# A change to a kernel

A Trainium2 kernel in raw Bass. Each change is traced through the code before it is run; then its result is given, and at the end why.

## The inputs

From the reference program:

~~~python
kernel_name = 'mk_decoder_postln_d2_seqx_r4_3867a3'
~~~

The reference program's inputs, by name, type and shape:

~~~text
x: float32 [4, 512, 512]
ctx_512: float32 [4, 512, 128]
L0_attn_Wq: float32 [512, 512]
L0_attn_bq: float32 [512]
L0_attn_Wk: float32 [512, 512]
L0_attn_bk: float32 [512]
L0_attn_Wv: float32 [512, 512]
L0_attn_bv: float32 [512]
L0_attn_Wo: float32 [512, 512]
L0_attn_bo: float32 [512]
L0_ffn_w_gate: float32 [2048, 512]
L0_ffn_w_up: float32 [2048, 512]
L0_ffn_w_down: float32 [512, 2048]
L1_attn_Wq: float32 [512, 512]
L1_attn_bq: float32 [512]
L1_attn_Wk: float32 [512, 512]
L1_attn_bk: float32 [512]
L1_attn_Wv: float32 [512, 512]
L1_attn_bv: float32 [512]
L1_attn_Wo: float32 [512, 512]
L1_attn_bo: float32 [512]
L1_xattn_Wq: float32 [128, 128]
L1_xattn_Wk: float32 [128, 128]
L1_xattn_gamma_raw: float32 []
L1_ffn_router_w: float32 [16, 512]
L1_ffn_router_bias: float32 [16]
L1_ffn_Wu: float32 [16, 512, 256]
L1_ffn_Wg: float32 [16, 512, 256]
L1_ffn_Wd: float32 [16, 256, 512]
L1_ffn_Su: float32 [1, 512, 512]
L1_ffn_Sg: float32 [1, 512, 512]
L1_ffn_Sd: float32 [1, 512, 512]
~~~

## The kernel

This version passes the check below. Parts that the changes do not touch are left out, as marked.

~~~python
import concourse.bass as bass
from concourse import mybir
from contextlib import ExitStack
F32 = mybir.dt.float32
F32R = mybir.dt.float32r
BF16 = mybir.dt.bfloat16
U32 = mybir.dt.uint32
I32 = mybir.dt.int32
ALU = mybir.AluOpType
ACT = mybir.ActivationFunctionType
AX = mybir.AxisListType
P = 128
NB = 4
S = 512
D = 512
NT = S // P
KC = D // P
BANK = 512
# ... lines 19 to 21 left out
class Steps:
    def __init__(self, eng, sem, turn, per):
        self.eng, self.sem, self.turn, self.per, self.n = eng, sem, turn, per, 0
    def __call__(self, inst):
        self.n += 1
        inst.then_inc(self.sem, 1)
        self.eng.wait_ge(self.sem, self.turn * self.per + self.n)
    def done(self):
        assert self.n == self.per, (self.n, self.per)
# ... lines 31 to 33 left out
    def _():
        nc.clear_and_free_semaphores(taken)
        nc.all_engine_barrier()
    def sem(name):
        taken.append(nc.alloc_semaphore(name=f"{tag}_{name}"))
        return taken[-1]
    return sem
RSTD_STEPS = 25
def rstd_steps(nc, stats, mean, var, y, a):
    v = nc.vector
    even, odd = stats[:, :, 0:3], stats[:, :, 3:6]
    yield v.tensor_tensor(mean, even[:, :, 1], odd[:, :, 1], ALU.add)
    yield v.tensor_tensor(a, even[:, :, 1], odd[:, :, 1], ALU.subtract)
    yield v.tensor_tensor(var, even[:, :, 2], odd[:, :, 2], ALU.add)
    yield v.tensor_scalar(mean, mean, 0.5, None, ALU.mult)
    yield v.tensor_tensor(a, a, a, ALU.mult)
    yield v.tensor_scalar(var, var, 1.0 / D, LN_EPS, ALU.mult, ALU.add)
    yield v.scalar_tensor_tensor(out=var, in0=a, scalar=0.25, in1=var, op0=ALU.mult, op1=ALU.add)
    yield v.tensor_scalar(a.bitcast(I32), var.bitcast(I32), 1, None, ALU.logical_shift_right)
    yield v.tensor_scalar(y.bitcast(I32), a.bitcast(I32), -1.0, 1597463007.0, ALU.mult, ALU.add)
    for _ in range(4):
        yield v.tensor_tensor(a, y, y, ALU.mult)
        yield v.tensor_tensor(a, a, var, ALU.mult)
        yield v.tensor_scalar(a, a, -0.5, 1.5, ALU.mult, ALU.add)
        yield v.tensor_tensor(y, y, a, ALU.mult)
# ... lines 59 to 64 stand in the diff
    yield from rstd_steps(nc, t["stats"][:], t["mean"][:], t["var"][:], t["rstd"][:], t["tmp"][:])
def emit_layernorm(nc, step, z, out, t):
    for inst in moment_steps(nc, t, z):
        step(inst)
    for i in range(NT):
        step(nc.vector.tensor_scalar(out[:, i, :], z[:, i, :], t["mean"][:, i:i + 1], t["rstd"][:, i:i + 1],
                                     ALU.subtract, ALU.mult))
LN_STEPS = RSTD_STEPS + 2 * NT
def ln_scratch(sb, tag):
    return dict(stats=sb(f"{tag}_stats", [P, NT, 6], F32), mean=sb(f"{tag}_mean", [P, NT], F32),
                var=sb(f"{tag}_var", [P, NT], F32), rstd=sb(f"{tag}_rstd", [P, NT], F32),
                tmp=sb(f"{tag}_tmp", [P, NT], F32))
def stage_self_attention(nc, tag, X, C, wts, bias_qk, bias_rows, x_src=None):
# ... lines 78 to 80 left out
    GROUPS = NB * G
    SCALE = HD ** -0.5
    MOMENTS = NT + RSTD_STEPS
    pe, ve, ac, gp = nc.tensor, nc.vector, nc.scalar, nc.gpsimd
    ctx = ExitStack()
    with ctx:
        sb = lambda n, s, d: ctx.enter_context(nc.sbuf_tensor(f"{tag}_{n}", s, d))
        ps = lambda n, s: ctx.enter_context(nc.psum_tensor(f"{tag}_{n}", s, F32))
        sem = own_semaphores(nc, ctx, f"{tag}")
# ... lines 90 to 108 left out
        M = [ps(f"M{i}", [P, 2 * BANK]) for i in range(2)]
        T = ps("T", [P, 2 * BANK])
# ... lines 111 to 122 left out
        shifted = sem("shifted")
        residual, moments, applied, tail = sem("residual"), sem("moments"), sem("applied"), sem("tail")
# ... lines 125 to 180 left out
        block = ctx.enter_context(nc.Block())
        @block.sync
        def _(sp):
            if x_src is not None:
                sp.dma_start(X[:, 0, :, :], x_src[:, 0, :, :]).then_inc(x_in, 16)
            sp.dma_start(WS[0], wts[0]).then_inc(w_in[0], 16)
            sp.dma_start(WS[1], wts[1]).then_inc(w_in[1], 16)
            sp.dma_start(BQK[:], bias_qk).then_inc(b_in, 16)
            sp.dma_start(BR[:], bias_rows).then_inc(b_in, 16)
            for w in range(2, 4):
                sp.wait_ge(w_lo, w - 1)
                sp.dma_start(WS[w % 2], wts[w]).then_inc(w_in[w % 2], 16)
            sp.wait_ge(ones_set, 2)
            for n in range(GROUPS):
                stack(sp, n, (0, 2))
                if x_src is not None and 1 <= n < NB:
                    sp.dma_start(X[:, n, :, :], x_src[:, n, :, :]).then_inc(x_in, 16)
        @block.gpsimd
        def _(pool):
# ... lines 200 to 204 left out
            def apply_norm(b):
                pool.wait_ge(residual, NT * (b + 1))
                pool.wait_ge(moments, MOMENTS * (b + 1))
                for i in range(NT):
                    gp.tensor_scalar(X[:, b, i, :], X[:, b, i, :], ln["mean"][:, i:i + 1], ln["rstd"][:, i:i + 1],
                                     ALU.subtract, ALU.mult).then_inc(applied, 1)
# ... lines 211 to 224 left out
        def _(act):
            act.sem_inc(t_free, 2)
            for x in plan:
# ... lines 228 to 231 left out
                elif x[0] == "M" and x[1] == "xt":
                    half = x[2][1]
                    act.wait_ge(m_full, at["xt", x[2]] + 1)
                    ac.activation(XTH[:, 2 * half:2 * half + 2, :].rearrange("p k s -> p (k s)"),
                                  M[at["xt", x[2]] % 2][:], ACT.Identity).then_inc(hi_done, 1)
                elif x[0] == "M" and x[1] == "qk":
# ... lines 238 to 246 left out
                    ac.activation(HL[:, 1, :], src[:, 0:BANK], ACT.Identity, bias=BQK[:, 0, c:c + 1]).then_inc(qk_hi, 1)
                    act.wait_ge(m_full, at["qk", n] + 1)
                    ac.activation(HL[:, 2, :], src[:, BANK:], ACT.Identity, bias=BQK[:, 1, c:c + 1]).then_inc(qk_hi, 1)
                elif x[0] == "M" and x[1] == "mt":
                    n = x[2]
                    act.wait_ge(m_free, drained("mt", n))
                    act.dma_start(QKS[R:R + 1, n % 2, 0, :, :].bitcast(F32).rearrange("p h (i q) -> p (h i) q", i=NT),
                                  mT[:, :].bitcast(F32)).then_inc(shifted, 16)
                elif x[0] == "S":
# ... lines 256 to 260 left out
                    for k in range(2):
                        bank = slice(BANK * k, BANK * (k + 1))
                        act.wait_ge(t_full, 2 * (5 * n + s) + k + 1)
                        ac.activation(PT[:, s, bank], T[:, bank], ACT.Exp, scale=SCALE).then_inc(t_free, 1)
                elif x[0] == "R":
# ... lines 266 to 270 left out
                    ac.activation(ATH[:, g, :], AQ[:], ACT.Identity).then_inc(at_hi, 1)
        @block.vector
        def _(dve):
            dve.sem_inc(m_free, 2)
            pending = iter(())
            def layernorm_moments(b):
                done = MOMENTS * b
                dve.wait_ge(m_free, drained("out", (b, 1)))
                if b >= 1:
                    dve.wait_ge(applied, NT * b)
# ... lines 281 to 362 left out
            step = Steps(dve, tail, 0, NT)
            for i in range(NT):
                step(ve.tensor_scalar(X[:, b, i, :], X[:, b, i, :], ln["mean"][:, i:i + 1], ln["rstd"][:, i:i + 1],
                                      ALU.subtract, ALU.mult))
            step.done()
        @block.tensor
        def _(t):
# ... lines 370 to 378 left out
            for x in plan:
# ... lines 380 to 458 left out
                elif x[0] == "P":
                    n, part = x[1:]
# ... lines 461 to 482 left out
def stage_cross_attention(nc, X, C, A, FW):
# ... lines 484 to 487 left out
    GROUPS = NB * KV
    STEPS_S = 16
    MOMENTS = NT + RSTD_STEPS
# ... lines 491 to 494 left out
    pe, ve, ac, gp = nc.tensor, nc.vector, nc.scalar, nc.gpsimd
    ctx = ExitStack()
    with ctx:
        sb = lambda n, s, d: ctx.enter_context(nc.sbuf_tensor(f"x0_{n}", s, d))
        ps = lambda n, s: ctx.enter_context(nc.psum_tensor(f"x0_{n}", s, F32))
        sem = own_semaphores(nc, ctx, f"x0")
# ... lines 501 to 519 left out
        cut = sb("cut", [P, 2, 3], F32)
        M = [ps(f"M{i}", [P, 2 * BANK]) for i in range(2)]
        T = [ps(f"T{i}", [P, BANK]) for i in range(3)]
# ... lines 523 to 531 left out
        x_out = sem("x_out")
# ... lines 533 to 536 left out
        shifted = sem("shifted")
        norm = sem("norm")
        added, moments, applied = sem("added"), sem("moments"), sem("applied")
# ... lines 540 to 573 left out
        block = ctx.enter_context(nc.Block())
# ... lines 575 to 667 left out
                gp.tensor_scalar(FW["mean"][:], wall[:, 0, :], 1.0 / (D * FF), FEPS, ALU.mult, ALU.max).then_inc(cut_made, 1)
                pool.wait_ge(cut_made, 1)
                for i, factor in enumerate((0.5, -0.5)):
                    gp.tensor_scalar(cut[:, i, :], FW["mean"][:], factor, None, ALU.mult).then_inc(cut_made, 1)
# ... lines 672 to 694 left out
                    gp.tensor_scalar(X[:, b, i, :], Z[b % 2][:, i, :], ln["mean"][:, i:i + 1], ln["rstd"][:, i:i + 1],
                                     ALU.subtract, ALU.mult).then_inc(applied, 1)
# ... lines 697 to 743 left out
        def _(dve):
# ... lines 745 to 748 left out
            step = Steps(dve, norm, 0, GROUPS + 1 + NT)
            delay, pending = 0, iter(())
            def layernorm_moments(b):
                done = MOMENTS * b
# ... lines 753 to 807 left out
                step(ve.tensor_scalar(X[:, b, i, :], z[:, i, :], ln["mean"][:, i:i + 1], ln["rstd"][:, i:i + 1],
                                      ALU.subtract, ALU.mult))
# ... lines 810 to 866 left out
def stage_ffn(nc, X, C, A, FW):
    F = 2048
    FC = F // P
    NTILE = NB * NT
    QB, EPS = 128.0, 1e-5
    CW = F ** -0.5
    pe, ve, ac, gp = nc.tensor, nc.vector, nc.scalar, nc.gpsimd
    ctx = ExitStack()
    with ctx:
        sb = lambda n, s, d: ctx.enter_context(nc.sbuf_tensor(f"ffn_{n}", s, d))
        ps = lambda n, w: ctx.enter_context(nc.psum_tensor(f"ffn_{n}", [P, w], F32))
        sem = own_semaphores(nc, ctx, f"ffn")
        XF = X[:].rearrange("p b i d -> p (b i) d")
# ... lines 880 to 889 left out
        small = lambda n, w: sb(n, [P, w], F32)
# ... lines 891 to 895 left out
        stats = sb("stats", [P, NTILE, 6], F32)
        mean, var, rstd, tmp = (small(n, NTILE) for n in ("mean", "var", "rstd", "tmp"))
# ... lines 898 to 914 left out
        z_done, stat, norm = sem("z_done"), sem("stat"), sem("norm")
# ... lines 916 to 925 left out
        block = ctx.enter_context(nc.Block())
        @block.sync
        def _(sp):
            sp.dma_start(WG[:].rearrange("p k n -> p (k n)"), FW["scratch"][0].rearrange("p q n -> p (q n)")).then_inc(gate_in, 16)
            sp.dma_start(WU[:].rearrange("p k n -> p (k n)"), FW["scratch"][1].rearrange("p q n -> p (q n)")).then_inc(up_in, 16)
            sp.dma_start(SIGN[:], A["signs"].rearrange("p (c n) -> p c n", c=4)[:, 0:2, 0:2 * P]).then_inc(sign_in, 16)
            sp.dma_start(WD[:].rearrange("p c n -> p (c n)"), FW["scratch"][2].rearrange("p q n -> p (q n)")).then_inc(down_in, 16)
        @block.gpsimd
        def _(pool):
            pool.memset(magic[:], MAGIC).then_inc(ones_set, 1)
            pool.wait_ge(prep, PREP)
            for t in range(NTILE):
                pool.wait_ge(xq_done, t)
                gp.tensor_scalar(XQF[:], XF[:, t, :], xscale[:, t:t + 1], MAGIC, ALU.mult, ALU.add).then_inc(xq1, 1)
                pool.wait_ge(xq1, t + 1)
                if t:
                    pool.wait_ge(xt_full, t)
                gp.tensor_scalar(XQ[:], XQF[:], MAGIC, QB - 1, ALU.subtract, ALU.min).then_inc(xq_done, 1)
        @block.scalar
        def _(act):
# ... lines 946 to 960 left out
            def scale(t, v):
                act.wait_ge(quant, QSTEPS * (t + 1))
                ac.activation(Y[:, HALVES[v]], Y[:, HALVES[v]], ACT.Identity, scale=yscale[:, 0:1],
                              bias=magic[:, 0:1]).then_inc(rounded, 1)
            def step(s):
# ... lines 966 to 994 left out
        def _(dve):
# ... lines 996 to 1005 left out
            def lower(t, v):
                dve.wait_ge(th_hi, 2 * t + v + 1)
                cs = slice(8 * v, 8 * v + 8)
                ve.tensor_tensor(ITL[:, cs, :].rearrange("p c n -> p (c n)"), TT[:],
                                 ITH[:, cs, :].bitcast(F32).rearrange("p c n -> p (c n)"), ALU.subtract).then_inc(th_free, 1)
# ... lines 1011 to 1023 left out
            def clip(t, v):
# ... lines 1025 to 1027 left out
                ve.tensor_scalar(YQ[:, HALVES[v]], Y[:, HALVES[v]], MAGIC, QB - 1, ALU.subtract, ALU.min).then_inc(yq_done, 1)
            def step(s):
# ... lines 1030 to 1059 left out
                if projected(s):
                    t = s - 3
                    dve.wait_ge(d_full, t + 1)
                    ve.scalar_tensor_tensor(out=XF[:, t, :], in0=GU[:, 0:BANK], scalar=deq[:, t:t + 1],
                                            in1=XF[:, t, :], op0=ALU.mult, op1=ALU.add).then_inc(d_free, 1)
# ... lines 1065 to 1078 left out
                if projected(s):
                    t = s - 3
                    dve.wait_ge(d_free, t + 1)
                    ve.bn_stats(stats[:, t, :], XF[:, t, :]).then_inc(stat, 1)
            for s in STEPS_F:
                step(s)
            dve.wait_ge(stat, NTILE)
            fin = Steps(dve, norm, 0, RSTD_STEPS + NTILE)
# ... lines 1087 to 1092 left out
        def _(t_):
# ... lines 1094 to 1162 left out
            def step(s):
# ... lines 1164 to 1189 left out
def stage_graph(nc, X, C, A):
    E, TOPK, HALVINGS = 128, 153, 25
    NTILE = NB * NT
    DVE_TILES = 8
    SCALE = 1.0 / (32 ** 0.5 * 4)
    pe, ve, ac, gp = nc.tensor, nc.vector, nc.scalar, nc.gpsimd
    ctx = ExitStack()
    with ctx:
        sb = lambda n, s, d: ctx.enter_context(nc.sbuf_tensor(f"graph_{n}", s, d))
        ps = lambda n, w: ctx.enter_context(nc.psum_tensor(f"graph_{n}", [P, w], F32))
        sem = own_semaphores(nc, ctx, f"graph")
        XF = X[:].rearrange("p b i d -> p (b i) d")
        small = lambda n, w: sb(n, [P, w], F32)
# ... lines 1203 to 1205 left out
        SIM = sb("SIM", [P, NTILE, S], F32)
        SIGM = sb("SIGM", [P, NT, S], F32)
        L = sb("L", [P, NT, S], F32)
        SUM = sb("SUM", [P, NT, S], F32)
        XS = sb("XS", [P, NT, S], F32)
        seen_v = sb("seen_v", [P, DVE_TILES, S], BF16)
        seen_a = sb("seen_a", [P, NTILE - DVE_TILES, S], BF16)
# ... lines 1213 to 1222 stand in the diff
        def _(sp):
            sp.dma_start(CT[:], A["ctxT"].rearrange("b e s -> e b s")).then_inc(q["loaded"], 16)
            sp.dma_start(WQK[:], A["graph_w"]).then_inc(q["loaded"], 16)
            sp.dma_start(graw[:], A["gamma"]).then_inc(q["loaded"], 16)
        @block.tensor
        def _(t):
            t.wait_ge(q["loaded"], 48)
            with t.Fori(0, NB) as b:
# ... lines 1231 to 1243 left out
            with t.Fori(0, NB) as b:
                t.wait_ge(q["masked"], b * NT + NT)
                for v in range(2):
                    t.wait_ge(q["summed"], b * 2 + v)
                    for j in range(2):
                        i = 2 * v + j
                        for m in range(NT):
                            last = pe.transpose(PP[2 * v][:, BANK * j + P * m:BANK * j + P * (m + 1)],
                                                L[:, m, P * i:P * (i + 1)], C["ident"][:])
                    last.then_inc(q["turned"], 1)
        @block.scalar
        def _(act):
            act.wait_ge(q["loaded"], 48)
            ac.activation(gamma[:], graw[:], ACT.Sigmoid).then_inc(q["gam"], 1)
            with act.Fori(0, NB) as b:
# ... lines 1259 to 1261 left out
                for v in range(2):
                    act.wait_ge(q["sim_full"], b * 2 + v + 1)
                    act.sem_inc(q["between"], 1)
                    ac.activation(SIM[:, bass.ds(b * NT + 2 * v, 2), :].rearrange("p i s -> p (i s)"), PP[1 + v][:],
                                  ACT.Copy, scale=SCALE).then_inc(q["sim_taken"], 1)
            with act.Fori(0, HALVINGS) as n:
                act.wait_ge(q["mid_done"], n + 1)
                for t in range(DVE_TILES, NTILE):
                    inst = ac.activation(seen_a[:, t - DVE_TILES, :], SIM[:, t, :], ACT.Sign, scale=-1.0,
# ... lines 1271 to 1285 stand in the diff
            pre = Steps(dve, q["gam2"], 0, 2)
            pre(ve.tensor_scalar(g2[:], gamma[:], -1.0, 2.0, ALU.mult, ALU.add))
            pre(ve.tensor_scalar(gh[:], gamma[:], 0.5, None, ALU.mult))
            with dve.Fori(0, NB) as b:
                r = Steps(dve, q["ranged"], b, 4)
                for v in range(2):
                    dve.wait_ge(q["sim_taken"], b * 2 + v + 1)
                    sim = SIM[:, bass.ds(b * NT + 2 * v, 2), :]
                    r(ve.tensor_reduce(low[:, bass.ds(b * NT + 2 * v, 2)], sim, AX.X, ALU.min))
                    r(ve.tensor_reduce(width[:, bass.ds(b * NT + 2 * v, 2)], sim, AX.X, ALU.max))
            first = Steps(dve, q["spread"], 0, 2)
            first(ve.tensor_tensor(width[:], width[:], low[:], ALU.subtract))
            first(ve.tensor_scalar(width[:], width[:], 0.5, None, ALU.mult))
            with dve.Fori(0, HALVINGS) as n:
                k = Steps(dve, q["halved"], n, 4)
                ve.tensor_tensor(mid[:], low[:], width[:], ALU.add).then_inc(q["mid_done"], 1)
                dve.wait_ge(q["mid_done"], n + 1)
                for t in range(DVE_TILES):
                    inst = ve.tensor_scalar(seen_v[:, t, :], SIM[:, t, :], mid[:, t:t + 1], 0.0, ALU.is_ge, ALU.add,
# ... lines 1305 to 1309 left out
                dve.wait_ge(q["counted_a"], n + 1)
                k(ve.scalar_tensor_tensor(out=take[:, DVE_TILES:], in0=count[:, DVE_TILES:],
                                          scalar=S + 1.5 - 2 * TOPK, in1=width[:, DVE_TILES:],
                                          op0=ALU.is_le, op1=ALU.mult))
# ... lines 1314 to 1329 stand in the diff
                    dve.wait_ge(q["summed"], b * 2 + v + 1)
                    for j in range(2):
                        i = 2 * v + j
                        dve.wait_ge(q["xs"], b * NT + i + 1)
                        ve.scalar_tensor_tensor(out=XF[:, b * NT + i, :], in0=SUM[:, i, :], scalar=gh[:, 0:1],
# ... lines 1335 to 1348 stand in the diff
    with ctx:
        T = {}
        def keep(n, shape, dtype):
            T[n] = ctx.enter_context(nc.sbuf_tensor(f"moe_{n}", shape, dtype))
        keep("share", [P, 2, NTILE], F32)
        keep("slot", [P, 2, NTILE], U32)
        keep("slot_token", [P, SLOT_TILES], U32)
        keep("weight_row", [P, SLOT_TILES], U32)
        dram = lambda n, shape, dt: nc.dram_tensor(f"moe_{n}", shape, dt, kind="Internal").ap()
        T["x_rows"] = dram("x_rows", (NTILE * P, D), F32)
        T["y_rows"] = dram("y_rows", (SLOT_TILES * P, D), F32)
# ... lines 1360 to 1366 stand in the diff
    ctx = ExitStack()
    with ctx:
        sb = lambda n, s, d: ctx.enter_context(nc.sbuf_tensor(f"share_{n}", s, d))
        ps = lambda n, w: ctx.enter_context(nc.psum_tensor(f"share_{n}", [P, w], F32))
        sem = own_semaphores(nc, ctx, f"share")
        XF = X[:].rearrange("p b i d -> p (b i) d")
# ... lines 1373 to 1417 left out
        block = ctx.enter_context(nc.Block())
        @block.sync
        def _(sp):
            sp.dma_start(RW[:], A["router_wT"].rearrange("(k p) e -> p k e", p=P)).then_inc(q["router_in"], 16)
            sp.dma_start(RB[:], A["router_b"]).then_inc(q["router_in"], 16)
            for j in range(2):
                sp.dma_start(RAW[:, j, :], A["experts"][NE + j]).then_inc(q["w_in"], 16)
            sp.dma_start(T["x_rows"].rearrange("(t p) d -> p t d", p=P), XF).then_inc(q["copied"], 16)
            sp.wait_ge(q["made"], 8)
            sp.dma_start(T["table"].rearrange("(p t) o -> p (t o)", p=P), zero[:]).then_inc(q["zeroed"], 16)
            sp.wait_ge(q["copied"], 16)
            sp.wait_ge(q["scattered"], 16 * 2 * NTILE)
            sp.dma_start(T["slot_token"][:], T["table"].rearrange("(p t) o -> p (t o)", p=P)).then_inc(q["table_in"], 16)
            sp.wait_ge(q["table_in"], 16)
        @block.gpsimd
        def _(pool):
            IMP = dict(allow_small_or_imprecise_dtypes=True)
            pool.iota(IOTA[:], pattern=[[0, NTILE], [1, NE]], base=0, channel_multiplier=0, **IMP).then_inc(q["made"], 1)
            pool.iota(token_id[:], pattern=[[P, NTILE]], base=0, channel_multiplier=1).then_inc(q["made"], 1)
            pool.iota(tile_no[:], pattern=[[1, SLOT_TILES]], base=0, channel_multiplier=0, **IMP).then_inc(q["made"], 1)
            pool.iota(row[:], pattern=[[0, 1]], base=0, channel_multiplier=1, **IMP).then_inc(q["made"], 1)
            pool.memset(ones[:], 1.0).then_inc(q["made"], 1)
            pool.memset(first[:], 0.0).then_inc(q["made"], 1)
            pool.memset(zero[:], 0).then_inc(q["made"], 1)
            pool.wait_ge(q["made"], 7)
            pool.affine_select(out=earlier[:], in_=ones[:], compare_op=ALU.is_gt, fill=0.0,
                               base=0, pattern=[[1, P]], channel_multiplier=-1).then_inc(q["made"], 1)
            pool.wait_ge(q["made"], 8)
            pool.wait_ge(q["zeroed"], 16)
            pool.wait_ge(q["routed"], ROUTE)
            for t in range(NTILE):
                for k in range(2):
                    pool.indirect_dma_start(out=T["table"], out_offset=bass.IndirectOffsetOnAxis(place[:, k, t:t + 1], 0),
                                            in_=token_id[:, t:t + 1], in_offset=None).then_inc(q["scattered"], 16)
            pool.wait_ge(q["scattered"], 16 * 2 * NTILE)
        @block.scalar
        def _(act):
            act.sem_inc(q["y_full"], DONE0)
            act.wait_ge(q["router_in"], 32)
            ac.activation(RWH[:], RW[:], ACT.Copy).then_inc(q["router_hi"], 1)
            for n in range(2 * NB):
                b, kk = n // 2, n % 2
                act.wait_ge(q["xt_full"], n + 1)
                ac.activation(XTH[:, 2 * kk:2 * kk + 2, S * b:S * (b + 1)], UG[n % 2][:].rearrange("p (k s) -> p k s", k=2),
                              ACT.Copy).then_inc(q["xt_hi"], 1)
            act.wait_ge(q["routed"], 4)
            ac.activation(EX[:], EX[:], ACT.Exp).then_inc(q["ex_done"], 1)
            act.wait_ge(q["w_in"], 32)
            with act.Fori(0, 2) as j:
                act.wait_ge(q["y_full"], j * (4 * NB) + DONE0)
                act.sem_inc(q["between"], 1)
                ac.activation(WH[:], RAW[:, bass.ds(j, 1), :].rearrange("p o w -> p (o w)"), ACT.Copy).then_inc(q["w_hi"], 1)
                for m in range(NB):
                    for h in range(2):
                        act.wait_ge(q["ug_full"], j * (2 * NB) + 2 * m + h + 1)
                        ac.activation(SU[:, h, :], UG[h][:, 0:BANK], ACT.Silu).then_inc(q["silu_done"], 1)
                    for h in range(2):
                        act.wait_ge(q["ug_free"], j * (2 * NB) + 2 * m + h + 1 + UG0)
                        ac.activation(HH[:, m % 2, h, :], H[:, h, :], ACT.Copy).then_inc(q["h_hi"], 1)
        @block.vector
        def _(dve):
            dve.wait_ge(q["router_hi"], 1)
            ve.tensor_tensor(RWL[:], RW[:], RWH[:].bitcast(F32), ALU.subtract).then_inc(q["router_lo"], 1)
            for n in range(2 * NB):
# ... lines 1482 to 1484 left out
                ve.tensor_tensor(XTL[:, 2 * kk:2 * kk + 2, cs], UG[n % 2][:].rearrange("p (k s) -> p k s", k=2),
                                 XTH[:, 2 * kk:2 * kk + 2, cs].bitcast(F32), ALU.subtract).then_inc(q["xt_lo"], 1)
# ... lines 1487 to 1489 left out
            spread = lambda col: col.to_broadcast([P, NTILE, NE])
# ... lines 1491 to 1538 left out
            dve.sem_inc(q["ug_free"], UG0)
            dve.sem_inc(q["h_lo"], H0)
            dve.sem_inc(q["y_free"], Y0)
            def gather(j, m):
                for i in range(NT):
                    dve.wait_ge(q["y_full"], j * (4 * NB) + 4 * m + i + 1 + DONE0)
                    ve.tensor_tensor(XF[:, m * NT + i, :], Y[i // 2][:, BANK * (i % 2):BANK * (i % 2 + 1)],
                                     XF[:, m * NT + i, :], ALU.add).then_inc(q["y_free"], 1)
            dve.wait_ge(q["copied"], 16)
            with dve.Fori(0, 2) as j:
                dve.wait_ge(q["w_hi"], j + 1)
                ve.tensor_tensor(WL[:], RAW[:, bass.ds(j, 1), :].rearrange("p o w -> p (o w)"), WH[:].bitcast(F32),
                                 ALU.subtract).then_inc(q["w_lo"], 1)
                for m in range(NB):
# ... lines 1553 to 1557 left out
                    for h in range(2):
                        u = 2 * m + h
                        dve.wait_ge(q["h_hi"], j * (2 * NB) + u + 1)
                        ve.tensor_tensor(HL[:, m % 2, h, :], H[:, h, :], HH[:, m % 2, h, :].bitcast(F32),
                                         ALU.subtract).then_inc(q["h_lo"], 1)
# ... lines 1563 to 1625 left out
def run_slots(nc, X, C, A, T, F, SLOT_TILES):
# ... lines 1627 to 1629 left out
    pe, ve, ac, gp = nc.tensor, nc.vector, nc.scalar, nc.gpsimd
    ctx = ExitStack()
    with ctx:
        sb = lambda n, s, d: ctx.enter_context(nc.sbuf_tensor(f"slots_{n}", s, d))
        ps = lambda n, w: ctx.enter_context(nc.psum_tensor(f"slots_{n}", [P, w], F32))
        sem = own_semaphores(nc, ctx, f"slots")
# ... lines 1636 to 1660 left out
        block = ctx.enter_context(nc.Block())
# ... lines 1662 to 1672 left out
        def _(pool):
            def fetch(t, i):
                i = i % RING
                pool.indirect_dma_start(out=XG[i], out_offset=None, in_=T["x_rows"],
                                        in_offset=bass.IndirectOffsetOnAxis(PICK[i][:, 0:1], 0)).then_inc(x_in[i], 16)
                pool.indirect_dma_start(out=RAW[i], out_offset=None, in_=weights,
                                        in_offset=bass.IndirectOffsetOnAxis(PICK[i][:, 1:2], 0)).then_inc(w_in[i], 16)
            def rest(t, i):
                pool.wait_ge(q["up_hi"], 2 * t + 2)
                gp.tensor_tensor(WL[i % 2][:, PARTS[1]], RAW[i % RING][:, PARTS[1]],
                                 WH[i % 2][:, PARTS[1]].bitcast(F32), ALU.subtract).then_inc(q["up_lo_pool"], 1)
# ... lines 1684 to 1687 left out
            def step(t, i):
                if has(t, 0, SLOT_TILES - RING):
                    pool.wait_ge(q["picked"], t + RING)
                    if has(t, 1, SLOT_TILES):
                        if not isinstance(t, int):
                            pool.sem_inc(q["between"], 1)
                        pool.wait_ge(q["down_lo"], t)
                        if not isinstance(t, int):
                            pool.sem_inc(q["between"], 1)
                        pool.wait_ge(q["up_lo_pool"], t)
                    if not isinstance(t, int):
                        pool.sem_inc(q["between"], 1)
                    fetch(t + RING - 1, i + RING - 1)
                if has(t, 0, SLOT_TILES - 2):
                    rest(t + 1, i + 1)
            run(pool, step)
        @block.sync
        def _(sp):
            def step(t, i):
                if has(t, 1, SLOT_TILES):
                    sp.wait_ge(q["y_taken"], t)
                    if not isinstance(t, int):
                        sp.sem_inc(q["between"], 1)
                    n = (i - 1) % RING
                    rows = slice(P * (t - 1), P * t) if isinstance(t, int) else bass.ds((t - 1) * P, P)
                    sp.dma_start(T["y_rows"][rows], YS[n]).then_inc(y_out[n], 16)
            run(sp, step)
            for n in range(RING):
                sp.wait_ge(y_out[n], 16 * TURNS)
        @block.scalar
        def _(act):
            def turned(t, i):
                act.wait_ge(q["xt_full"], t + 1)
                ac.activation(XTH[i % 2], XT[:], ACT.Copy).then_inc(q["x_hi"], 1)
            def up_weights(t, i, turn):
                act.wait_ge(w_in[i % RING], turn * 16 + 16)
                if has(t, 2, SLOT_TILES):
                    act.wait_ge(q["u_full"], t - 1)
                for part in PARTS:
                    ac.activation(WH[i % 2][:, part], RAW[i % RING][:, part], ACT.Copy).then_inc(q["up_hi"], 1)
            up_weights(0, 0, 0)
            turned(0, 0)
            def step(t, i):
                turn = t // RING if isinstance(t, int) else None
                if has(t, 0, SLOT_TILES - 2):
                    if turn is not None:
                        nxt = (t + 1) // RING
                        act.wait_ge(w_in[(i + 1) % RING], nxt * 16 + 16)
                    else:
                        act.wait_ge(w_in[(i + 1) % RING], (t - i) * (16 // RING) + (16 if i + 1 < RING else 32))
                    if has(t, 1, SLOT_TILES):
                        act.wait_ge(q["u_full"], t)
                    for part in PARTS:
                        ac.activation(WH[(i + 1) % 2][:, part], RAW[(i + 1) % RING][:, part],
                                      ACT.Copy).then_inc(q["up_hi"], 1)
                if has(t, 1, SLOT_TILES):
                    act.wait_ge(q["ht_full"], t)
                    ac.activation(HH[:], HT[:, 0:F], ACT.Copy).then_inc(q["h_hi"], 1)
                if has(t, 0, SLOT_TILES - 2):
                    turned(t + 1, i + 1)
                if has(t, 0, SLOT_TILES - 1):
                    act.wait_ge(q["u_full"], t + 1)
                    ac.activation(SU[i % 2], U[i % 2][:, 0:F], ACT.Silu).then_inc(q["silu_done"], 1)
                    if has(t, 2, SLOT_TILES):
                        act.wait_ge(q["y_full"], t - 1)
                    ac.activation(WH[i % 2][:, DOWN], RAW[i][:, DOWN], ACT.Copy).then_inc(q["down_hi"], 1)
            run(act, step)
        @block.vector
        def _(dve):
# ... lines 1757 to 1761 left out
            def turned_rest(t, i):
                dve.wait_ge(q["x_hi"], t + 1)
                ve.tensor_tensor(XTL[i % 2], XT[:], XTH[i % 2].bitcast(F32), ALU.subtract).then_inc(q["x_lo"], 1)
            def up_rest(t, i):
                dve.wait_ge(q["up_hi"], 2 * t + 1)
                ve.tensor_tensor(WL[i % 2][:, PARTS[0]], RAW[i % RING][:, PARTS[0]],
                                 WH[i % 2][:, PARTS[0]].bitcast(F32), ALU.subtract).then_inc(q["up_lo"], 1)
# ... lines 1769 to 1772 left out
            def step(t, i):
# ... lines 1774 to 1777 left out
                if has(t, 1, SLOT_TILES):
                    dve.wait_ge(q["h_hi"], t)
                    ve.tensor_tensor(HL[:], HT[:, 0:F], HH[:].bitcast(F32), ALU.subtract).then_inc(q["h_lo"], 1)
# ... lines 1781 to 1794 left out
                if has(t, 0, SLOT_TILES - 1):
                    dve.wait_ge(q["down_hi"], t + 1)
                    ve.tensor_tensor(WL[i % 2][:, DOWN], RAW[i][:, DOWN], WH[i % 2][:, DOWN].bitcast(F32),
                                     ALU.subtract).then_inc(q["down_lo"], 1)
            run(dve, step)
        @block.tensor
        def _(t_):
# ... lines 1802 to 1809 left out
            def step(t, i):
# ... lines 1811 to 1839 left out
                if has(t, 1, SLOT_TILES):
# ... lines 1841 to 1846 left out
                    for hp, wp in ((HH, WH[r]), (HL, WH[r]), (HH, WL[r])):
                        for h in range(2):
                            last = pe.matmul(Y[r][:], hp[:, P * h:P * (h + 1)], wp[:, UGW + D * h:UGW + D * (h + 1)],
                                             start=(n == 0), stop=(n == 5))
# ... lines 1851 to 1859 stand in the diff
        sem = own_semaphores(nc, ctx, f"combine")
# ... lines 1861 to 1868 stand in the diff
        def _(pool):
            for t in range(NTILE):
                if t >= RING:
                    pool.wait_ge(added, 2 * (t - RING) + 2)
                for k in range(2):
                    pool.indirect_dma_start(out=YG[t % RING][:, k, :], out_offset=None, in_=T["y_rows"],
                                            in_offset=bass.IndirectOffsetOnAxis(T["slot"][:, k, t:t + 1], 0)
# ... lines 1876 to 1895 stand in the diff
             identb=sb("identb", [P, P], BF16),
             mask_qk=sb("mask_qk", [P, P], F32R), mask_kq=sb("mask_kq", [P, P], F32R))
    with ExitStack() as c2:
# ... lines 1899 to 1901 left out
        block = c2.enter_context(nc.Block())
        @block.gpsimd
        def _(pool):
            pool.memset(C["ident"][:], 0.0).then_inc(made, 1)
            pool.memset(mk[:], 0.0).then_inc(made, 1)
            pool.wait_ge(made, 2)
            pool.affine_select(out=C["ident"][:], in_=C["ident"][:], compare_op=ALU.not_equal, fill=1.0,
                               base=0, pattern=[[-1, P]], channel_multiplier=1).then_inc(made, 1)
            pool.affine_select(out=mk[:, 0, :], in_=mk[:, 0, :], compare_op=ALU.is_ge, fill=NEG,
                               base=0, pattern=[[-1, P]], channel_multiplier=1).then_inc(made, 1)
            pool.affine_select(out=mk[:, 1, :], in_=mk[:, 1, :], compare_op=ALU.is_ge, fill=NEG,
                               base=0, pattern=[[1, P]], channel_multiplier=-1).then_inc(made, 1)
        @block.vector
        def _(dve):
            dve.wait_ge(made, 5)
            nc.vector.tensor_copy(C["identr"][:], C["ident"][:])
            nc.vector.tensor_copy(C["identb"][:], C["ident"][:])
            nc.vector.tensor_copy(C["mask_qk"][:], mk[:, 0, :])
            nc.vector.tensor_copy(C["mask_kq"][:], mk[:, 1, :])
    return C
def store_x(nc, X, out):
    with nc.semaphore("x_out") as x_out, nc.Block() as block:
        @block.sync
        def _(sp):
            sp.dma_start(out, X[:]).then_inc(x_out, 16)
            sp.wait_ge(x_out, 16)
def build(nc, A, out, stages="ABFCEM"):
    ctx = ExitStack()
# ... lines 1930 to 1935 stand in the diff
                  mean=ctx.enter_context(nc.sbuf_tensor("ffn_wmean", [P, 3], F32)),
                  chunks=ffn_weight_chunks(A))
        for s in stages:
            if s in "AC":
                l = "L0_attn" if s == "A" else "L1_attn"
                stage_self_attention(nc, l, X, C, [A[f"{l}_W{w}T"].rearrange("(k p) n -> p k n", p=P) for w in "qkvo"],
                                     A[f"{l}_bqk"], A[f"{l}_rows"], x_src if s == "A" else None)
            if s == "B":
                stage_cross_attention(nc, X, C, A, FW)
            if s == "F":
                stage_ffn(nc, X, C, A, FW)
# ... lines 1947 to 1954 stand in the diff
    as_np = {k: np.asarray(v) for k, v in inputs.items()}
    A["x"] = as_np["x"]
    for l in ("L0_attn", "L1_attn"):
# ... lines 1958 to 1965 left out
    for _ in range(6):
# ... lines 1967 to 1993 left out
~~~

## The check

Each version is built for the chip and then run in the instruction-level simulator with its race detector on. The run must end, and the outputs must be finite and agree with the reference within bounds. A version can fail by a data race, a semaphore race, a deadlock, NaN or inf, wrong values, a read of memory that it has not written, or a refusal by the build. The simulator fills memory that was never written with NaN and refuses most reads of bytes that still belong to an earlier tile.

## Change 1, to the kernel above

~~~diff
--- before.py
+++ after.py
@@ -59,6 +59,8 @@
 def emit_rstd(nc, step, stats, mean, var, y, a):
     for inst in rstd_steps(nc, stats, mean, var, y, a):
         step(inst)
+def emit_shift(nc, step, mean, rstd, shift):
+    step(nc.vector.scalar_tensor_tensor(out=shift, in0=mean, scalar=-1.0, in1=rstd, op0=ALU.mult, op1=ALU.mult))
 def moment_steps(nc, t, z):
     for i in range(NT):
         yield nc.vector.bn_stats(t["stats"][:, i, :], z[:, i, :])
@@ -1213,10 +1215,11 @@
         graw, gamma, g2, gh = (small(n, 1) for n in ("graw", "gamma", "g2", "gh"))
         low, width, mid, count, take = (small(n, NTILE) for n in ("low", "width", "mid", "count", "take"))
         stats = sb("stats", [P, NTILE, 6], F32)
-        mean, var, rstd, tmp = (small(n, NTILE) for n in ("mean", "var", "rstd", "tmp"))
+        mean, var, rstd, tmp, shift = (small(n, NTILE) for n in ("mean", "var", "rstd", "tmp", "shift"))
+        EARLY = NTILE - NT
         PP = [ps(f"P{i}", 2 * BANK) for i in range(4)]
         names = ("loaded qk_full qk_taken sim_full sim_taken ranged mid_done counted_v counted_a gam gam2 "
-                 "sigm xs masked turned summed spread halved z_done stat norm between")
+                 "sigm xs masked turned summed spread halved z_done stat norm shifted applied between")
         q = {n: sem(n) for n in names.split()}
         block = ctx.enter_context(nc.Block())
         @block.sync
@@ -1271,15 +1274,25 @@
                                          bias=mid[:, t:t + 1], accum_out=count[:, t:t + 1])
                 inst.then_inc(q["counted_a"], 1)
             act.wait_ge(q["gam2"], 2)
-            with act.Fori(0, NB) as b:
-                act.wait_ge(q["masked"], b * NT)
-                act.sem_inc(q["between"], 1)
+            def norm_tile(t):
+                ac.activation(XF[:, t, :], XF[:, t, :], ACT.Identity, scale=rstd[:, t:t + 1],
+                              bias=shift[:, t:t + 1]).then_inc(q["applied"], 1)
+            for b in range(NB):
+                if b:
+                    act.wait_ge(q["masked"], b * NT)
                 for i in range(NT):
                     ac.activation(SIGM[:, i, :], SIM[:, b * NT + i, :], ACT.Sigmoid).then_inc(q["sigm"], 1)
-                act.wait_ge(q["z_done"], b * NT)
-                act.sem_inc(q["between"], 1)
+                if b:
+                    act.wait_ge(q["z_done"], b * NT)
                 for i in range(NT):
                     ac.activation(XS[:, i, :], XF[:, b * NT + i, :], ACT.Identity, scale=g2[:, 0:1]).then_inc(q["xs"], 1)
+            act.wait_ge(q["shifted"], 1)
+            for t in range(EARLY):
+                norm_tile(t)
+            act.wait_ge(q["shifted"], 2)
+            for t in range(EARLY, EARLY + NT // 2):
+                norm_tile(t)
+            act.wait_ge(q["applied"], EARLY + NT // 2)
         @block.vector
         def _(dve):
             dve.wait_ge(q["gam"], 1)
@@ -1314,16 +1327,27 @@
                 k(ve.tensor_tensor(low[:], low[:], take[:], ALU.add))
                 k(ve.tensor_scalar(width[:], width[:], 0.5, None, ALU.mult))
                 k.done()
-            with dve.Fori(0, NB) as b:
-                dve.wait_ge(q["turned"], b * 2)
+            def moments(part, lo, hi):
+                dve.wait_ge(q["stat"], hi)
+                fin = Steps(dve, q["norm"], 0, (RSTD_STEPS + 1) * (part + 1))
+                fin.n = (RSTD_STEPS + 1) * part
+                cut = lambda a: a[:, lo:hi]
+                emit_rstd(nc, fin, stats[:, lo:hi, :], cut(mean), cut(var), cut(rstd), cut(tmp))
+                emit_shift(nc, fin, cut(mean), cut(rstd), cut(shift))
+                dve.sem_inc(q["shifted"], 1)
+            for b in range(NB):
+                if b:
+                    dve.wait_ge(q["turned"], b * 2)
                 for i in range(NT):
                     dve.wait_ge(q["sigm"], b * NT + i + 1)
-                    ve.scalar_tensor_tensor(out=L[:, i, :], in0=SIM[:, b * NT + i, :], scalar=low[:, bass.ds(b * NT + i, 1)],
+                    ve.scalar_tensor_tensor(out=L[:, i, :], in0=SIM[:, b * NT + i, :], scalar=low[:, b * NT + i:b * NT + i + 1],
                                             in1=SIGM[:, i, :], op0=ALU.is_ge, op1=ALU.mult).then_inc(q["masked"], 1)
+                if b == NB - 1:
+                    moments(0, 0, EARLY)
                 for v in range(2):
                     dve.wait_ge(q["turned"], b * 2 + v + 1)
                     dve.wait_ge(q["masked"], b * NT + NT)
-                    if v == 0:
+                    if v == 0 and b:
                         dve.wait_ge(q["z_done"], b * NT)
                     ve.tensor_tensor(SUM[:, 2 * v:2 * v + 2, :].rearrange("p i s -> p (i s)"), PP[2 * v][:],
                                      L[:, 2 * v:2 * v + 2, :].rearrange("p i s -> p (i s)"), ALU.add).then_inc(q["summed"], 1)
@@ -1335,14 +1359,12 @@
                                                 in1=XS[:, i, :], op0=ALU.mult, op1=ALU.add).then_inc(q["z_done"], 1)
                         dve.wait_ge(q["z_done"], b * NT + i + 1)
                         ve.bn_stats(stats[:, b * NT + i, :], XF[:, b * NT + i, :]).then_inc(q["stat"], 1)
-            dve.wait_ge(q["stat"], NTILE)
-            fin = Steps(dve, q["norm"], 0, RSTD_STEPS + NTILE)
-            emit_rstd(nc, fin, stats[:], mean[:], var[:], rstd[:], tmp[:])
-            for t in range(NTILE):
-                fin(ve.tensor_scalar(XF[:, t, :], XF[:, t, :], mean[:, t:t + 1], rstd[:, t:t + 1],
-                                     ALU.subtract, ALU.mult))
-            fin.done()
-def stage_experts(nc, X, C, A):
+            moments(1, EARLY, NTILE)
+            last = Steps(dve, q["between"], 0, NT // 2)
+            for t in range(EARLY + NT // 2, NTILE):
+                last(ve.tensor_scalar(XF[:, t, :], XF[:, t, :], mean[:, t:t + 1], rstd[:, t:t + 1],
+                                      ALU.subtract, ALU.mult))
+def stage_experts(nc, X, C, A, out):
     NE, F, NTILE = 16, 256, NB * NT
     SLOT_TILES = 2 * NTILE + NE
     ctx = ExitStack()
@@ -1360,7 +1382,7 @@
         T["table"] = dram("table", (P * SLOT_TILES, 1), U32)
         route_and_share(nc, X, C, A, T, NE, F, SLOT_TILES)
         run_slots(nc, X, C, A, T, F, SLOT_TILES)
-        combine_slots(nc, X, T)
+        combine_slots(nc, X, T, out)
 def route_and_share(nc, X, C, A, T, NE, F, SLOT_TILES):
     NTILE = NB * NT
     pe, ve, ac, gp = nc.tensor, nc.vector, nc.scalar, nc.gpsimd
@@ -1851,9 +1873,10 @@
                             n += 1
                     last.then_inc(q["y_full"], 1)
             run(t_, step)
-def combine_slots(nc, X, T):
+def combine_slots(nc, X, T, out):
     NTILE, RING = NB * NT, 4
-    ve = nc.vector
+    EARLY = NTILE - NT
+    ve, ac = nc.vector, nc.scalar
     ctx = ExitStack()
     with ctx:
         sb = lambda n, s, d: ctx.enter_context(nc.sbuf_tensor(f"combine_{n}", s, d))
@@ -1861,8 +1884,9 @@
         XF = X[:].rearrange("p b i d -> p (b i) d")
         YG = [sb(f"YG{i}", [P, 2, D], F32) for i in range(RING)]
         stats = sb("stats", [P, NTILE, 6], F32)
-        mean, var, rstd, tmp = (sb(n, [P, NTILE], F32) for n in ("mean", "var", "rstd", "tmp"))
-        added, stat, norm = sem("added"), sem("stat"), sem("norm")
+        mean, var, rstd, tmp, shift = (sb(n, [P, NTILE], F32) for n in ("mean", "var", "rstd", "tmp", "shift"))
+        added, stat, norm, shifted = sem("added"), sem("stat"), sem("norm"), sem("shifted")
+        applied_a, applied_v, x_out = sem("applied_a"), sem("applied_v"), sem("x_out")
         y_in = [sem(f"y_in{i}") for i in range(RING)]
         block = ctx.enter_context(nc.Block())
         @block.gpsimd
@@ -1876,20 +1900,48 @@
                                             ).then_inc(y_in[t % RING], 16)
         @block.vector
         def _(dve):
+            def moments(part, lo, hi):
+                dve.wait_ge(stat, hi)
+                fin = Steps(dve, norm, 0, (RSTD_STEPS + 1) * (part + 1))
+                fin.n = (RSTD_STEPS + 1) * part
+                cut = lambda a: a[:, lo:hi]
+                emit_rstd(nc, fin, stats[:, lo:hi, :], cut(mean), cut(var), cut(rstd), cut(tmp))
+                emit_shift(nc, fin, cut(mean), cut(rstd), cut(shift))
+                dve.sem_inc(shifted, 1)
             for t in range(NTILE):
+                if t == EARLY:
+                    moments(0, 0, EARLY)
                 dve.wait_ge(y_in[t % RING], 32 * (t // RING + 1))
                 for k in range(2):
                     ve.scalar_tensor_tensor(out=XF[:, t, :], in0=YG[t % RING][:, k, :], scalar=T["share"][:, k, t:t + 1],
                                             in1=XF[:, t, :], op0=ALU.mult, op1=ALU.add).then_inc(added, 1)
                     dve.wait_ge(added, 2 * t + k + 1)
                 ve.bn_stats(stats[:, t, :], XF[:, t, :]).then_inc(stat, 1)
-            dve.wait_ge(stat, NTILE)
-            fin = Steps(dve, norm, 0, RSTD_STEPS + NTILE)
-            emit_rstd(nc, fin, stats[:], mean[:], var[:], rstd[:], tmp[:])
-            for t in range(NTILE):
-                fin(ve.tensor_scalar(XF[:, t, :], XF[:, t, :], mean[:, t:t + 1], rstd[:, t:t + 1],
-                                     ALU.subtract, ALU.mult))
-            fin.done()
+            moments(1, EARLY, NTILE)
+            for t in range(EARLY + NT // 2, NTILE):
+                ve.tensor_scalar(XF[:, t, :], XF[:, t, :], mean[:, t:t + 1], rstd[:, t:t + 1],
+                                 ALU.subtract, ALU.mult).then_inc(applied_v, 1)
+        @block.scalar
+        def _(act):
+            def norm_tile(t):
+                ac.activation(XF[:, t, :], XF[:, t, :], ACT.Identity, scale=rstd[:, t:t + 1],
+                              bias=shift[:, t:t + 1]).then_inc(applied_a, 1)
+            act.wait_ge(shifted, 1)
+            for t in range(EARLY):
+                norm_tile(t)
+            act.wait_ge(shifted, 2)
+            for t in range(EARLY, EARLY + NT // 2):
+                norm_tile(t)
+        @block.sync
+        def _(sp):
+            for b in range(NB - 1):
+                sp.wait_ge(applied_a, NT * (b + 1))
+                sp.dma_start(out[:, b, :, :], X[:, b, :, :]).then_inc(x_out, 16)
+            sp.wait_ge(applied_a, EARLY + NT // 2)
+            sp.dma_start(out[:, NB - 1, 0:NT // 2, :], X[:, NB - 1, 0:NT // 2, :]).then_inc(x_out, 16)
+            sp.wait_ge(applied_v, NT // 2)
+            sp.dma_start(out[:, NB - 1, NT // 2:, :], X[:, NB - 1, NT // 2:, :]).then_inc(x_out, 16)
+            sp.wait_ge(x_out, 16 * (NB + 1))
 def make_constants(nc, ctx):
     sb = lambda n, s, d: ctx.enter_context(nc.sbuf_tensor(n, s, d))
     C = dict(ident=sb("ident", [P, P], F32), identr=sb("identr", [P, P], F32R),
@@ -1930,6 +1982,7 @@
     with ctx:
         X = ctx.enter_context(nc.sbuf_tensor("X", [P, NB, NT, D], F32))
         x_src = A["x"].rearrange("b (i p) d -> p b i d", p=P)
+        out_rows = out.rearrange("b (i p) d -> p b i d", p=P)
         C = make_constants(nc, ctx)
         FW = dict(scratch=[nc.dram_tensor(f"ffn_w{w}", (P, 4, 2048), BF16, kind="Internal").ap() for w in range(3)],
                   sums=nc.dram_tensor("ffn_sums", (P, 3), F32, kind="Internal").ap(),
@@ -1947,8 +2000,9 @@
             if s == "E":
                 stage_graph(nc, X, C, A)
             if s == "M":
-                stage_experts(nc, X, C, A)
-        store_x(nc, X, out.rearrange("b (i p) d -> p b i d", p=P))
+                stage_experts(nc, X, C, A, out_rows)
+        if "M" not in stages:
+            store_x(nc, X, out_rows)
 def layout(inputs):
     import numpy as np
     A = {}
~~~

### Trace

1. Hunks in order.
 - `emit_shift`: new DVE step, shift = (mean * -1) * rstd.
 - Graph setup: adds `shift`, `EARLY` = 16-4 = 12, and semaphores `shifted` and `applied`.
 - Graph scalar: `Fori` becomes a Python loop, its two `between` increments go, and ACT normalises tiles 0..13 of `XF`.
 - Graph vector: `Fori` becomes a Python loop, `moments` runs in two parts, and DVE normalises tiles 14 and 15 through `Steps(dve, q["between"], 0, 2)`.
 - `stage_experts` and `combine_slots` take `out`. Combine gets the same split plus an SP store with `x_out`.
 - `build`: `store_x` runs only without stage M.

2. Step counts. `rstd_steps` yields 9 + 4*4 = 25 instructions, equal to `RSTD_STEPS`, so a part has 26 with the shift. Part 0 has `fin.n` = 0 and waits `norm` at 1..26. Part 1 starts at 26 and waits 27..52. With turn 0, `self.turn * self.per + self.n` is simply n. No overlap, and nothing else printed increments graph `norm` now that the old `fin` is gone.

3. New operands. `cut(mean)` is [128, 12] or [128, 4]. The bitcast keeps a 4-byte width. `stats[:, lo:hi, :]` is then sliced `[:, :, 0:3]`, giving matching shapes. ACT takes `scale=rstd[:, t:t+1]` and `bias=shift[:, t:t+1]`; the Trainium skill states for ScalarE that `out = func(scale * in + bias)` accepts per-partition pointers for both. So the result is x*rstd - mean*rstd, the same normalisation in fp32. `shift` is written by `emit_shift` before any read. The extra buffer is 64 bytes of data per partition, in graph and in combine.

4. Do the removed loop waits lose an order?
 - b=0 drops waits whose target was 0.
 - b=1: ACT waits `masked` >= 4 before overwriting `SIGM`, and `z_done` >= 4 before overwriting `XS`. DVE waits `turned` >= 2 before overwriting `L`, and `z_done` >= 4 before `SUM`.
 - b=3: the targets are 12, 12, 6 and 12.
 These equal the old register values. The removed `between` increments had no printed wait.

5. Does `moments(0, 0, 12)` stall the pipeline? It stands at b=3 after the four `masked` increments, and waits `stat` >= 12. Those come from `bn_stats` of b=0..2, already issued. PE can transpose meanwhile. ACT finishes b=3's sigmoid and, after `z_done` >= 12, its `XS` work, then waits `shifted` >= 1. DVE raises that with `dve.sem_inc(q["shifted"], 1)` after the wait `norm` >= 26. No cycle arises.

6. Can ACT's in-place write of `XF[:, t, :]`, t=0..11, meet a DVE access? DVE at b=3 touches tiles 12..15 only. Its earlier `bn_stats` reads are complete by `stat` >= 12, which precedes `shifted`. ACT's own `XS` reads at b=3 are of tiles 12..15. While ACT reads columns 0..11 of `rstd` and `shift`, part 1 writes columns 12..15: disjoint bytes. Tiles 12 and 13 wait `shifted` >= 2, after `stat` >= 16 and `norm` >= 52. Tiles 14 and 15 on DVE read `mean` and `rstd` after the same step waits.

7. `last = Steps(dve, q["between"], 0, NT // 2)`: is `between` at zero there? It is not. The first ACT loop still has `act.sem_inc(q["between"], 1)` twice in each of four trips, so it holds at least 8. The waits for 1 and 2 are therefore already met, and they do not prove that tiles 14 and 15 are done.

8. Is that a semaphore race? Each printed ACT increment precedes an activation that raises `sim_taken`, and DVE waited `sim_taken` up to 8 long before. So those increments are ordered before DVE's waits, and the waits for 1 and 2 are met by a fixed set of them. DVE's own increments come later still. Lines 1231-1243 and 1259-1261 are left out and could hold other `between` increments; no guess is made.

9. Is it a data race? Tiles 14 and 15 do not overlap, so they need no order between them. The next reader is `sp.dma_start(T["x_rows"]..., XF)` in a new `Block`, with no wait of its own. What orders it is the end of the graph `Block` and the `all_engine_barrier` in the semaphore cleanup. The question is whether that covers an engine write still running. `make_constants` answers from the printed code: its four `tensor_copy` instructions have no increment at all, yet PE uses `C["ident...]`-type constants in later stages, and `mk`, which the last two read, is released at the block's end. Since that version passes under the detector, the block's end must cover engine completion. The same covers the clear of `between` after DVE's last increments. The weak waits are redundant rather than fatal.

10. Combine. At t=12, `moments(0, 0, 12)` waits `stat` >= 12, already issued. Pool may be up to four tiles ahead in the `YG` ring and waits on `added` as before: no cycle. ACT tiles 0..11 wait `shifted` 1, tiles 12 and 13 wait 2. DVE's work on tiles 12..15 between the parts shares no bytes with ACT's tiles 0..11.

11. Store. SP waits `applied_a` >= 4, 8, 12, then 14. The increments sit on the activations themselves, and the Trainium skill's page on PSUM says ScalarE's queue is strict FIFO and that engine-attached updates fire on completion, so each count names the finished tiles. Tiles 14 and 15 wait `applied_v` >= 2, whose only increments are DVE's two. DMAs: three batches plus two halves = 5, so 80 in all; `16 * (NB + 1)` = 80. Only the full total is waited, so sharing `x_out` hides no partial count. All of `out` is covered: batches 0..2, then halves 0:2 and 2:4 of batch 3.

12. `build`: the default order "ABFCEM" ends with M, so X is final when combine stores it. `out_rows` has the layout formerly given to `store_x`. `ac` is defined in combine, and `out` is passed through both calls.

13. Weighing. The riskiest place is the reuse of `between`, whose waits are already met. It is closed by the block's end, as shown by the unsignalled copies in `make_constants`, and by the `sim_taken` order for the ACT increments. A strict view of a semaphore raised by two engines remains the main doubt. The other new accesses are closed by `shifted`, `norm`, `applied_a` and `applied_v`. The forecast is a pass.

Verdict before the run: it passes the check (chance of passing: 75 in 100).

### Result

The version passed the check. It also gave the right result on a Trainium2 chip.

## Why change 1 passed

A near version failed with a data race:

~~~text
RaceCondition: Single-core race (core 0)
READ(graph_mean) without proper synchronization with prior op WRITE(graph_mean) which is DVE instruction #2152, but this READ is only synchronized with DVE instructions through #2151.
Prior Instruction I-20003 : DVE TensorTensor wait:S[graph_stat]>=16 out=[dt.float32@graph_mean_set+12:[[16, 128], [1, 4]]] in=[dt.float32@graph_stats_set+73:[[96, 128], [6, 4]], dt.float32@graph_stats_set+76:[[96, 128], [6, 4]]] op=AluOpType.add  update:S[graph_norm]++1
[cut]
~~~

From that version to this one:

~~~diff
--- before.py
+++ after.py
@@ -1330,6 +1330,6 @@
             def moments(part, lo, hi):
                 dve.wait_ge(q["stat"], hi)
-                fin = Steps(dve, q["norm"], 0, (RSTD_STEPS - NT + 1) * (part + 1))
-                fin.n = (RSTD_STEPS - NT + 1) * part
+                fin = Steps(dve, q["norm"], 0, (RSTD_STEPS + 1) * (part + 1))
+                fin.n = (RSTD_STEPS + 1) * part
                 cut = lambda a: a[:, lo:hi]
                 emit_rstd(nc, fin, stats[:, lo:hi, :], cut(mean), cut(var), cut(rstd), cut(tmp))
@@ -1903,6 +1903,6 @@
             def moments(part, lo, hi):
                 dve.wait_ge(stat, hi)
-                fin = Steps(dve, norm, 0, (RSTD_STEPS - NT + 1) * (part + 1))
-                fin.n = (RSTD_STEPS - NT + 1) * part
+                fin = Steps(dve, norm, 0, (RSTD_STEPS + 1) * (part + 1))
+                fin.n = (RSTD_STEPS + 1) * part
                 cut = lambda a: a[:, lo:hi]
                 emit_rstd(nc, fin, stats[:, lo:hi, :], cut(mean), cut(var), cut(rstd), cut(tmp))
~~~

`RSTD_STEPS` is 25, and `rstd_steps` yields 9 + 4*4 = 25 instructions. `emit_shift` adds one, so part 0 raises `norm` by 26. Part 1 continues on the same semaphore. Each wait covers its own instruction only if part 1 starts counting at 26. `fin.n = (RSTD_STEPS + 1) * part` gives that, so the waits run from 27 to 52.

The near version started part 1 at 25 - 4 + 1 = 22. Its first four waits ask for 23 to 26, which part 0 had already supplied, and every later wait is four instructions short. The prior instruction in the message is part 1's first step: the DVE add that waits `graph_stat` >= 16, writes four `graph_mean` elements at +12 and raises `graph_norm`. The reader is cut off; it is likely the fourth step, `v.tensor_scalar(mean, mean, 0.5, None, ALU.mult)`, issued after waits 23, 24 and 25 that prove nothing about that write.

The deciding rule comes from the code and a skill page. `Steps` waits for a cumulative count, and the Trainium skill's VectorE page says its DRAIN does not make a same-engine read-after-write safe. Combine has the same count; its faulty form is not named in the message.

The trace in hindsight. The forecast was right. Step 2 decided it: 26 instructions per part, part 1 starting at 26 and waiting 27 to 52. 

Step 13 named `between` as the riskiest place, while the near version broke at the `norm` base, which step 2 had already closed. The pass settles step 8's doubt about left-out `between` increments for the checker. Step 9 rested partly on unprinted lines: the allocation of `mk` and the start of the semaphore cleanup. The run is consistent with its inference that the block's end covers DVE's last writes, but shows no separate test of it.

To carry over. When a chain of counted waits is split into parts that share one semaphore, recount the increments of each part and check that the next part's base equals their sum; a lower base gives waits that are already met.
